# A change to a kernel

A Trainium2 kernel in raw Bass for eight cores. Each change is traced through the code before it is run; then its result is given, and at the end why.

## The inputs

From the reference program:

~~~python
kernel_name = 'mk_seq_postln_d1_jaxref_2048_2bb85c'
def setup_inputs(seed: int = 0):
    np.random.seed(seed)
    _w = jnp.asarray
    def _L0_attn_setup():
        import jax, jax.numpy as jnp
        import numpy as np
        DIM = 2048
        B, T = (8, 2048)
        def _layernorm(x, g, b, eps=1e-05):
            m = jnp.mean(x, axis=-1, keepdims=True)
            v = jnp.mean(jnp.square(x - m), axis=-1, keepdims=True)
            return (x - m) / jnp.sqrt(v + eps) * g + b
        def _shift(x):
            return jnp.pad(x[:, :-1, :], ((0, 0), (1, 0), (0, 0)))
        key = jax.random.key(seed)
        ks = jax.random.split(key, 16)
        d = DIM
        s = 0.02
        inp = {'x': jax.random.normal(ks[0], (B, T, d), dtype=jnp.float32), 'ln1_g': jnp.ones((d,), jnp.float32), 'ln1_b': jnp.zeros((d,), jnp.float32), 'ln2_g': jnp.ones((d,), jnp.float32), 'ln2_b': jnp.zeros((d,), jnp.float32), 'tm_w': jnp.zeros((d,), jnp.float32), 'tm_u': jnp.zeros((d,), jnp.float32), 'tm_mu_r': jax.random.uniform(ks[1], (d,), jnp.float32), 'tm_mu_k': jax.random.uniform(ks[2], (d,), jnp.float32), 'tm_mu_v': jax.random.uniform(ks[3], (d,), jnp.float32), 'tm_Wr': jax.random.normal(ks[4], (d, d), jnp.float32) * s, 'tm_Wk': jax.random.normal(ks[5], (d, d), jnp.float32) * s, 'tm_Wv': jax.random.normal(ks[6], (d, d), jnp.float32) * s, 'tm_Wout': jax.random.normal(ks[7], (d, d), jnp.float32) * s, 'cm_mu_r': jax.random.uniform(ks[8], (d,), jnp.float32), 'cm_mu_k': jax.random.uniform(ks[9], (d,), jnp.float32), 'cm_Wr': jax.random.normal(ks[10], (d, d), jnp.float32) * s, 'cm_Wk': jax.random.normal(ks[11], (d, d), jnp.float32) * s, 'cm_Wv': jax.random.normal(ks[12], (d, d), jnp.float32) * s}
        return inp
    _L0_attn_in = _L0_attn_setup()
    def _L0_ffn_setup():
        import jax, jax.numpy as jnp
        import numpy as np
        B, S, D_IN, D_OUT = (4, 2048, 2048, 2048)
        EPS = 1e-10
        key = jax.random.key(seed)
        kx, kw, kb = jax.random.split(key, 3)
        x = jax.random.normal(kx, (B, S, D_IN), dtype=jnp.float32)
        weight = jax.random.normal(kw, (D_OUT, D_IN), dtype=jnp.float32) * 0.02
        bias = jax.random.normal(kb, (D_OUT,), dtype=jnp.float32) * 0.02
        return {'x': x, 'weight': weight, 'bias': bias}
    _L0_ffn_in = _L0_ffn_setup()
    _d = {
        "L0_attn_x": _L0_attn_in["x"],
        "L0_attn_ln1_g": _L0_attn_in["ln1_g"],
        "L0_attn_ln1_b": _L0_attn_in["ln1_b"],
        "L0_attn_ln2_g": _L0_attn_in["ln2_g"],
        "L0_attn_ln2_b": _L0_attn_in["ln2_b"],
        "L0_attn_tm_w": _L0_attn_in["tm_w"],
        "L0_attn_tm_u": _L0_attn_in["tm_u"],
        "L0_attn_tm_mu_r": _L0_attn_in["tm_mu_r"],
        "L0_attn_tm_mu_k": _L0_attn_in["tm_mu_k"],
        "L0_attn_tm_mu_v": _L0_attn_in["tm_mu_v"],
        "L0_attn_tm_Wr": _L0_attn_in["tm_Wr"],
        "L0_attn_tm_Wk": _L0_attn_in["tm_Wk"],
        "L0_attn_tm_Wv": _L0_attn_in["tm_Wv"],
        "L0_attn_tm_Wout": _L0_attn_in["tm_Wout"],
        "L0_attn_cm_mu_r": _L0_attn_in["cm_mu_r"],
        "L0_attn_cm_mu_k": _L0_attn_in["cm_mu_k"],
        "L0_attn_cm_Wr": _L0_attn_in["cm_Wr"],
        "L0_attn_cm_Wk": _L0_attn_in["cm_Wk"],
        "L0_attn_cm_Wv": _L0_attn_in["cm_Wv"],
        "L0_ffn_weight": _L0_ffn_in["weight"],
        "L0_ffn_bias": _L0_ffn_in["bias"],
    }
    _x0 = _d["L0_attn_x"]
    _d["L0_attn_x"] = jax.random.normal(jax.random.fold_in(jax.random.key(seed), 1), (4, 2048, 2048), dtype=_x0.dtype)
    del _x0
    return _d
~~~

## The kernel

This version passes the check below. Parts that the changes do not touch are left out, as marked.

~~~python
import math
import numpy as np
import concourse.bass as bass
import concourse.mybir as mybir
# ... lines 5 to 10 stand in the diff
D = 2048
CH = 16
# ... lines 13 to 22 stand in the diff
V_G1, V_B1, V_G2, V_B2, V_U, V_MU, V_CMU, V_FB, V_MASK = 0, 1, 2, 3, 4, 5, 8, 10, 11
def _f32(x):
    return np.float32(x)
def unit_order():
    head = [("r", 0), ("k", 0), ("v", 0), ("r", 1), ("k", 1), ("v", 1), ("r", 2)]
    order = [(w, s, b) for b in range(3) for w, s in head]
    for s in range(2, SL):
# ... lines 30 to 40 left out
ORDER = unit_order()
U = {key: i for i, key in enumerate(ORDER)}
ON_ACT = ("r", "k", "ck", "cr")
def eviction_counts():
    act, dve, counts = 0, 0, {}
    for key in ORDER:
        if key[0] in ON_ACT:
            act += 1
            counts[key] = act
        else:
            dve += 1
# ... lines 52 to 77 stand in the diff
    holder = {}
    for i, key in enumerate(keys):
        j = slots[i]
        count[j] = count.get(j, 0) + 1
        use.append(16 * count[j])
        prev.append(last_unit[holder[j]] + 1 if j in holder else 0)
        holder[j] = key
    return keys, slots, use, prev
LOADS, SLOT, LANDED, FREE_AT = load_plan()
LOAD = {key: i for i, key in enumerate(LOADS)}
# ... lines 88 to 98 left out
def lo_of(stage, b):
    if b:
        return 0
    return 1 if stage in ("r", "k", "v", "o") else 2
def build_program():
    nc = bass.Bass("TRN2", target_bir_lowering=False)
    xB = nc.dram_tensor("xB", [3, 128, CH, XP], F32, kind="ExternalInput").ap()
    wt = {w: nc.dram_tensor(f"wt_{w}", [SL, 128, CH, 128], F32, kind="ExternalInput").ap()
# ... lines 107 to 142 stand in the diff
    be = at("be", [128, 2, 344], F32, o_); o_ += 2752
    ones = at("ones", [128, 128], F32, o_); o_ += 512
    vec = at("vec", [128, 12, CH], F32, o_); o_ += 768
    ush = at("ush", [128, CH], F32, o_); o_ += 64
    absacc = at("absacc", [128, 32], F32, o_); o_ += 128
    absacc1 = at("absacc1", [128, 1], F32, o_); o_ += 32
    theta = at("theta", [128, 1], F32, o_); o_ += 32
    scale_t = at("scale_t", [128, 1], F32, o_); o_ += 32
# ... lines 151 to 156 left out
    fx1 = at("fx1", [128, 3, 2], F32, o_); o_ += 32
    fx2 = at("fx2", [128, 3, 2], F32, o_); o_ += 32
# ... lines 159 to 163 left out
    ps = [nc.alloc_psum_tensor(f"ps{i}", [128, 512], F32) for i in range(8)]
    P_SUM, P_SQ = 6, 7
    def sem(name):
        return nc.alloc_semaphore(name)
    s_vec, s_ones, s_con = sem("s_vec"), sem("s_ones"), sem("s_con")
    s_sx = [sem(f"s_sx{i}") for i in range(8)]
    s_xa = [sem(f"s_xa{i}") for i in range(4)]
    s_xp = [sem(f"s_xp{i}") for i in range(8)]
    s_w = [sem(f"s_w{i}") for i in range(16)]
    s_mm, s_ea, s_ed = sem("s_mm"), sem("s_ea"), sem("s_ed")
    s_sq1, s_st1, s_st = sem("s_sq1"), sem("s_st1"), sem("s_st")
    s_msq, s_var, s_rs, s_ab = sem("s_msq"), sem("s_var"), sem("s_rs"), sem("s_ab")
    s_ln = sem("s_ln")
    s_y, s_z = sem("s_y"), sem("s_z")
    s_a1, s_l1, s_fix1, s_fx = sem("s_a1"), sem("s_l1"), sem("s_fix1"), sem("s_fx")
    s_v1 = sem("s_v1")
    s_ff = [sem("s_ff0"), sem("s_ff1")]
    s_abs, s_thm, s_th, s_scr = sem("s_abs"), sem("s_thm"), sem("s_th"), sem("s_scr")
    s_tern = sem("s_tern")
# ... lines 183 to 195 stand in the diff
        return x4h[s0 // 8][:, b, s0 % 8:s0 % 8 + n, :]
    def x4c(b, s):
        return x4h[s // 8][:, b, s % 8, :]
    def bcast(row, n, c0, c1_):
        return row[:, c0:c1_].unsqueeze(1).to_broadcast([128, n, c1_ - c0])
# ... lines 201 to 210 left out
    def z_count(n):
        return 8 * (n + 1) if n < 3 else 24 + 4 * (n - 2)
    def ln_cols(n):
        if n < 3:
# ... lines 215 to 220 stand in the diff
            if n >= 1:
                e.wait_ge(s_st1, 16 * (n - 1) + 2 * (g + 1))
            e.dma_start(out=sx[:, g, :, :], in_=xB[n, :, 2 * g:2 * g + 2, :]).then_inc(s_sx[g], 16)
        def load_xa(n, g):
            q = 8 * n + g
            if q >= 4:
                e.wait_ge(s_l1, 6 * (q - 3))
                if q - 4 < 8:
                    e.wait_ge(s_fix1, q - 3)
            e.dma_start(out=xa[:, q % 4, :, :], in_=xB[n, :, 2 * g:2 * g + 2, :]).then_inc(s_xa[q % 4], 16)
# ... lines 231 to 248 left out
        for h in range(32):
            if h >= 2:
                e.wait_ge(s_abs, h - 1)
            e.dma_start(out=ff_dst(h), in_=half(h)).then_inc(s_ff[h % 2], 16)
        e.wait_ge(s_abs, 32)
        def tern_load(t):
            if t >= 2:
                e.wait_ge(s_tern, t - 1)
# ... lines 257 to 299 stand in the diff
        def load(i):
# ... lines 301 to 316 stand in the diff
        done = 0
        for cst, mu, nj, gi, bi in ((c1, V_MU, 3, V_G1, V_B1), (c2, V_CMU, 2, V_G2, V_B2)):
            g_bc = vec[:, gi:gi + 1, :].to_broadcast([128, nj, CH])
            b_bc = vec[:, bi:bi + 1, :].to_broadcast([128, nj, CH])
# ... lines 321 to 330 left out
        for g in range(8):
            kk = slice(2 * g, 2 * g + 2)
# ... lines 333 to 335 left out
            if g >= 1:
                e.wait_ge(s_fix1, g)
            e.tensor_mul(fx1[:, :, :], zc, c1["mug"][:, :, kk]).then_inc(s_fx, 1)
            e.tensor_mul(fx2[:, :, :], zq, c1["ng"][:, :, kk]).then_inc(s_fx, 1)
            e.wait_ge(s_fx, f + 1)
            e.tensor_add(fx1[:, :, :], fx1[:, :, :], c1["mub"][:, :, kk]).then_inc(s_fx, 1)
            e.wait_ge(s_fx, f + 2)
            e.tensor_add(fx2[:, :, :], fx2[:, :, :], c1["nb"][:, :, kk]).then_inc(s_fx, 1)
            e.wait_ge(s_fx, f + 4)
            e.tensor_scalar(fx2[:, :, :], fx2[:, :, :], vec[:, V_MASK, 0:1], None, ALU.mult).then_inc(s_fx, 1)
# ... lines 346 to 352 stand in the diff
            i += 1
        def fix2(j, out, gate, value, done_sem, f):
# ... lines 355 to 363 left out
            e.tensor_scalar(gx2[:, :], gx2[:, :], vec[:, V_MASK, 0:1], None, ALU.mult).then_inc(s_gx, 1)
# ... lines 365 to 367 left out
        e.wait_ge(s_z, z_count(3))
        e.tensor_copy(zs[:, :, :], X[:, 0, 1:17, 2:4]).then_inc(s_zs, 1)
# ... lines 370 to 381 left out
    def tensor_prog(e):
        def ln1_stats(n):
            e.wait_ge(s_ab, n)
            for g in range(8):
                q = 8 * n + g
                e.wait_ge(s_sx[g], 16 * (n + 1))
                for c in range(2):
                    mm = e.matmul(ps[P_SUM][:, 0:343], ones[:, :], sx[:, g, c, 0:343],
                                  start=(g == 0 and c == 0), stop=(g == 7 and c == 1))
                mm.then_inc(s_st1, 1)
                e.wait_ge(s_sq1, q + 1)
                for c in range(2):
                    mm = e.matmul(ps[P_SQ][:, 0:343], ones[:, :], sqt[:, q % 2, c, 0:343],
                                  start=(g == 0 and c == 0), stop=(g == 7 and c == 1))
                mm.then_inc(s_st1, 1)
        def ln_stats(n):
            c0, _ = ln_cols(n)
            e.wait_ge(s_ab, n)
            e.wait_ge(s_sf, 2 * (n - 3) + 1)
            e.matmul(ps[P_SUM][:, c0:343], ones[:, :], S[S_SET[n]][:, 0, c0:343],
                     start=True, stop=True).then_inc(s_st, 1)
            e.wait_ge(s_sf, 2 * (n - 3) + 2)
            e.matmul(ps[P_SQ][:, c0:343], ones[:, :], S2[S_SET[n]][:, 0, c0:343],
                     start=True, stop=True).then_inc(s_st, 1)
        def unit(w, s, b):
            key = (w, s, b)
# ... lines 408 to 416 stand in the diff
            if w == "o" and first:
                e.wait_ge(s_ed, EV[("v", 15, b)])
            if w == "cr" and first:
# ... lines 420 to 422 left out
            if w == "cv" and first:
                e.wait_ge(s_ea, EV[("ck", 15, b)])
            if w == "ck" and first and b == 0:
                e.wait_ge(s_fk, 1)
            for k in range(CH):
                if w == "r" and first:
                    if b == 0 and k % 2 == 0:
                        e.wait_ge(s_fix1, k // 2 + 1)
                    elif b:
# ... lines 432 to 434 left out
                if w == "ck" and first and b:
                    e.wait_ge(s_lk, 16 * b + k + 1)
# ... lines 437 to 443 stand in the diff
                    rhs = Xh[:, b, k + 1, W + lo:2 * W]
                else:
                    rhs = Xh[:, b, k, lo:W]
                mm = e.matmul(bank(key)[:, lo:W], lhs[:, k, :], rhs,
                              start=(k == 0), stop=(k == CH - 1))
            mm.then_inc(s_mm, 1)
        e.wait_ge(s_ones, 1)
        ln1_stats(0)
        ln1_stats(1)
        for i, key in enumerate(ORDER):
# ... lines 454 to 480 stand in the diff
        def square1(n, g):
            q = 8 * n + g
            e.wait_ge(s_sx[g], 16 * (n + 1))
            if q >= 2:
                e.wait_ge(s_st1, 2 * (q - 1))
            e.activation(sqt[:, q % 2, :, 0:343], sx[:, g, :, 0:343], AF.Square).then_inc(s_sq1, 1)
        def math(n):
            c0, c1_ = ln_cols(n)
            a, bt = al[:, n % 2, c0:c1_], be[:, n % 2, c0:c1_]
            wait_sum(e, n)
            if n >= 2:
                e.wait_ge(s_z, z_count(n - 2))
            e.activation(bt, ps[P_SUM][:, c0:c1_], AF.Square).then_inc(s_msq, 1)
            e.wait_ge(s_var, n + 1)
            e.activation(a, a, AF.Ln, bias=_f32(EPS_LN)).then_inc(s_ln, 1)
            e.wait_ge(s_ln, n + 1)
            e.activation(a, a, AF.Exp, bias=_f32(0.0), scale=_f32(-0.5)).then_inc(s_rs, 1)
# ... lines 498 to 510 left out
        def evict(w, s, b):
            key = (w, s, b)
            lo = lo_of(w, b)
            e.wait_ge(s_mm, U[key] + 1)
            if w in ("r", "k") and s >= 1:
                e.wait_ge(s_ed, EV[("v", s - 1, b)])
            if w == "cr" and s >= 1:
                e.wait_ge(s_ed, EV[("cv", s - 1, b)])
            if w == "k":
                e.activation(s_t[:, b, lo:W], bank(key)[:, lo:W], AF.Sigmoid,
                             bias=ush[:, s:s + 1]).then_inc(s_ea, 1)
            elif w in ("r", "cr"):
                e.activation(r_t[:, b, lo:W], bank(key)[:, lo:W], AF.Sigmoid).then_inc(s_ea, 1)
            else:
                i = U[key] - U[("ck", 0, 0)]
                e.activation(tmp[:, i % 2, lo:W], bank(key)[:, lo:W], AF.Relu).then_inc(s_rl, 1)
                e.wait_ge(s_rl, i + 1)
                e.wait_ge(s_lr, 16 * b + s + 1)
                if b == 0 and s == 0:
                    e.wait_ge(s_zs, 1)
                e.activation(Xh[:, b, s + 1, W + lo:2 * W], tmp[:, i % 2, lo:W],
                             AF.Square).then_inc(s_ea, 1)
        def square(n, p, src, last):
            lo = ln_cols(n)[0] - 1
            e.wait_ge(s_ed, EV[last])
            if p == 0:
                if n in S_PREV:
                    e.wait_ge(s_st, 2 * (S_PREV[n] - 2))
                dst = S2[S_SET[n]]
            else:
                f = FOLD[(n, p)]
                if f >= 2:
                    e.wait_ge(s_fQ, f - 1)
# ... lines 544 to 555 stand in the diff
                         scale=c2["mug"][:, j, k:k + 1]).then_inc(s_a2, 1)
# ... lines 557 to 565 stand in the diff
            square1(0, g)
        math(0)
# ... lines 568 to 571 left out
        math(1)
        e.wait_ge(s_ones, 2)
        for n in (1, 2):
            b = n - 1
            for g in range(8):
# ... lines 577 to 587 left out
                elif g == 6:
                    evict("r", 2, b)
            if n == 1:
                math(2)
        for key in (("r", 0), ("k", 0), ("r", 1), ("k", 1), ("r", 2)):
            evict(*key, 2)
        for s in range(2, SL):
            for w in "rk":
# ... lines 596 to 643 stand in the diff
                if s % 2 == 0 and s >= 2:
                    square3(b, s - 1)
        for b in range(3):
            for s in range(SL - TAIL, SL):
# ... lines 648 to 654 stand in the diff
                for k in range(16):
# ... lines 656 to 667 stand in the diff
                    x3(2, 2 * (s - 8) + 1)
        math(11)
    def vector_prog(e):
        def math(n):
            c0, c1_ = ln_cols(n)
            a, bt = al[:, n % 2, c0:c1_], be[:, n % 2, c0:c1_]
            wait_sq(e, n)
            e.wait_ge(s_msq, n + 1)
            e.scalar_tensor_tensor(a, bt, -1.0, ps[P_SQ][:, c0:c1_], ALU.mult,
                                   ALU.add).then_inc(s_var, 1)
            e.wait_ge(s_rs, n + 1)
            e.scalar_tensor_tensor(bt, ps[P_SUM][:, c0:c1_], -1.0, a, ALU.mult,
                                   ALU.mult).then_inc(s_ab, 1)
        def normalize(n, q, src, size):
            c0, c1_ = ln_cols(n)
            e.wait_ge(s_ab, n + 1)
            e.tensor_mul(src, src, bcast(al[:, n % 2, :], size, c0, c1_)).then_inc(s_y, 1)
            e.wait_ge(s_y, q + 1)
            e.tensor_add(src, src, bcast(be[:, n % 2, :], size, c0, c1_)).then_inc(s_z, 1)
# ... lines 687 to 690 left out
        def lerp1(n, g):
            q = 8 * n + g
            lo = lo_of("r", n)
            e.wait_ge(s_z, q + 1)
            for c in range(2):
                k = 2 * g + c
                for j in range(3):
# ... lines 698 to 704 stand in the diff
            key = ("v", s, b)
            lo = lo_of("v", b)
            i = EV[key] - 1
            e.wait_ge(s_mm, U[key] + 1)
            e.wait_ge(s_ea, max(EV[("k", s, b)], EV[("r", s, b)]))
            e.tensor_mul(tmp[:, i % 2, lo:W], bank(key)[:, lo:W], s_t[:, b, lo:W]).then_inc(s_v1, 1)
            e.wait_ge(s_v1, i + 1)
            e.tensor_mul(mb[:, s, W * b + lo:W * b + W], tmp[:, i % 2, lo:W],
                         r_t[:, b, lo:W]).then_inc(s_ed, 1)
        def absum(h):
            e.wait_ge(s_ff[h % 2], 16 * (h // 2 + 1))
            e.reduce_sum(absacc[:, h:h + 1], ffst[:, h % 2, :], AX.X,
                         apply_absolute_value=True).then_inc(s_abs, 1)
        def tern(t):
            e.wait_ge(s_ff[t % 2], 16 * (16 + t // 2 + 1))
            if t >= 2:
                e.wait_ge(s_wts[t % 2], 16 * (t // 2))
# ... lines 722 to 731 stand in the diff
            cc = slice(1 + lo, 343)
            sum_t, sq_t = S[S_SET[n]], S2[S_SET[n]]
            if p == 1:
                if n in S_PREV:
                    e.wait_ge(s_st, 2 * (S_PREV[n] - 2))
                e.tensor_add(sum_t[:, :, cc], prev, cur).then_inc(s_fS, 1)
            else:
                e.wait_ge(s_fS, FOLD[(n, p - 1)] + 1)
                e.tensor_add(sum_t[:, :, cc], sum_t[:, :, cc], cur).then_inc(s_fS, 1)
                e.wait_ge(s_fQ, FOLD[(n, p - 1)] + 1)
            e.wait_ge(s_sq, SQI[(n, p)] + 1)
            e.tensor_add(sq_t[:, :, cc], sq_t[:, :, cc], sqt[:, f % 2, :, cc]).then_inc(s_fQ, 1)
# ... lines 744 to 751 left out
            e.tensor_add(sq_t[:, 0, cc], sq_t[:, 0, cc], sq_t[:, 1, cc]).then_inc(s_sf, 1)
# ... lines 753 to 763 stand in the diff
                e.wait_ge(s_ed, EV[("o", 2 * p + 1, b)])
                fold(3 + b, p, X[:, b, 2 * p + 1:2 * p + 3, 1 + lo:343],
                     X[:, b, 2 * p - 1:2 * p + 1, 1 + lo:343])
        def z2(b, g):
# ... lines 768 to 779 stand in the diff
            e.wait_ge(s_a2, m + 1)
            if j == 0:
                e.wait_ge(s_mm, U[("o", 15, b)] + 1)
                dst = mb[:, k, W * b + lo:W * b + W]
            else:
                if b == 0:
                    e.wait_ge(s_zs, 1)
                if k:
                    e.wait_ge(s_lr, 16 * b + k)
                dst = Xh[:, b, k, lo:W]
# ... lines 790 to 827 stand in the diff
        e.wait_ge(s_con, 8)
        for n in range(3):
            math(n)
            z1(n, 0)
            for g in range(8):
# ... lines 833 to 837 left out
                if n >= 1 and g == 5:
# ... lines 839 to 871 stand in the diff
                if b == 2 and s < 9:
# ... lines 873 to 898 stand in the diff
                evict_cv(s, b)
                if s % 2 == 0 and s >= 2:
                    fold4(6, "cv", b, s // 2 - 1)
        for b in range(3):
            for s in range(SL - TAIL, SL):
# ... lines 904 to 914 left out
            fold4(6, "cv", b, 7)
            fold_end(6 + b)
        for b in range(3):
            n = 8 + b
            for s in range(SL):
# ... lines 920 to 928 stand in the diff
        math(11)
        for g in range(4):
            z3(11, 2, g)
    with nc.Block() as block:
        @block.sync
        def _(e):
            sync_prog(e)
        @block.scalar
        def _(e):
            scalar_prog(e)
        @block.vector
        def _(e):
            vector_prog(e)
        @block.tensor
        def _(e):
            tensor_prog(e)
        @block.gpsimd
        def _(e):
# ... lines 947 to 954 left out
def kernel(**inp):
# ... lines 956 to 968 left out
    for c in range(8):
# ... lines 970 to 976 left out
        for i in range(3):
            xb[i, :, :, 0:W + 1] = xt[W * i:W * i + W + 1].reshape(W + 1, CH, 128).transpose(2, 1, 0)
        v = vecs.copy()
        v[:, V_MASK, :] = float(half)
        in_maps.append({"xB": xb, "vecs": v, **weights})
    res = run_bass_kernel_spmd(nc, in_maps, core_ids=list(range(8)))
# ... lines 983 to 988 stand in the diff
~~~

## The check

Each version is built for the chip and then run in the instruction-level simulator with its race detector on. The run must end, and the outputs must be finite and agree with the reference within bounds. A version can fail by a data race, a semaphore race, a deadlock, NaN or inf, wrong values, a read of memory that it has not written, or a refusal by the build. The simulator fills memory that was never written with NaN and refuses most reads of bytes that still belong to an earlier tile. The race detector takes semaphore waits and drains, with what follows from them, as order. Queue order serves between TensorE's matmuls and transposes, except in the row-tile case below; on another engine it does not order a compute instruction's write after an earlier compute instruction's read, whatever the distance. It also counts as data races, when nothing orders them, two engines on one PSUM bank and 32-partition quadrant, reads included; two matmuls from different row tiles of one tiling mode into one bank and quadrant; and two Pool instructions in which different Q7 cores both read or both write the same 16 partitions, the cores being counted from each operand's start partition. A wait on an engine's compute instruction covers its earlier compute instructions. Most reads of SBUF or PSUM bytes last written under another tensor's name are refused, padding included.

## Change 1, to the kernel above

~~~diff
--- before.py
+++ after.py
@@ -5,6 +5,7 @@
 from concourse.bass_utils import run_bass_kernel_spmd
 F32 = mybir.dt.float32
 BF16 = mybir.dt.bfloat16
+FP8 = mybir.dt.float8e4
 AF = mybir.ActivationFunctionType
 ALU = mybir.AluOpType
 AX = mybir.AxisListType
@@ -13,10 +14,10 @@
 SL = 16
 W = 342
 T = 3 * W
-XP = 352
+XP = 344
 EARLY = 7
 TAIL = 3
-FF1 = 24
+FF1 = 20
 C_SHIFT = float(-math.log(float(np.float32(1e-8))))
 EPS_LN = 1e-5
 FFN_EPS = 1e-10
@@ -52,26 +53,28 @@
             counts[key] = dve
     return counts
 EV = eviction_counts()
+MPOS = {"k": 0, "v": 1, "r": 2}
+def load_key(w, s, b):
+    return (w, s // 2) if w == "f8" else (w, s)
 def load_plan():
-    keys = []
-    for w, s, b in ORDER:
-        key = (w, s, b) if w == "f8" else (w, s)
+    keys, last_unit = [], {}
+    for i, unit in enumerate(ORDER):
+        key = load_key(*unit)
         if key not in keys:
             keys.append(key)
-    last_unit = {}
-    for i, (w, s, b) in enumerate(ORDER):
-        last_unit[(w, s, b) if w == "f8" else (w, s)] = i
+        last_unit[key] = i
     ring1 = [7 + i for i in range(7)]
-    n_rkv = 48
-    o_first = [ring1[(n_rkv + i) % 7] for i in range(7)]
-    by_o = o_first + [0, 1, 2, 3, 4, 5, 6, 14, 15]
-    ring4 = [j for j in by_o if 8 <= j <= 13] + [14]
+    freed = [ring1[i % 7] for i in range(41, 48)]
+    by_o = freed[:5] + list(range(7)) + freed[5:] + [14, 15]
+    ring4 = [j for j in by_o if 8 <= j <= 14]
     slots = []
     for i, key in enumerate(keys):
         if key[0] in "rkv":
             slots.append(ring1[i % 7])
         elif key[0] in ("o", "ck"):
             slots.append(by_o[key[1]])
+        elif key == ("f8", 7):
+            slots.append(15)
         else:
             slots.append(ring4[(i - 80) % 7])
     count, use, prev = {}, [], []
@@ -107,36 +110,37 @@
           for w in ("r", "k", "v", "o", "ck", "cr", "cv")}
     wtf = nc.dram_tensor("wt_ffn", [SL, 128, CH, 128], F32, kind="ExternalInput").ap()
     vec_d = nc.dram_tensor("vecs", [128, 12, CH], F32, kind="ExternalInput").ap()
-    outB = nc.dram_tensor("outB", [3, 128, CH, W], F32, kind="ExternalOutput").ap()
+    outB = nc.dram_tensor("outB", [3, 128, CH, XP], F32, kind="ExternalOutput").ap()
     x1s = nc.dram_tensor("x1s", [3, 128, CH, XP], F32, kind="Internal").ap()
-    wts = nc.dram_tensor("wts", [SL, 128, CH, 128], BF16, kind="Internal").ap()
+    wts = nc.dram_tensor("wts", [SL // 2, 128, 2, CH, 128], FP8, kind="Internal").ap()
     B0 = (nc.sbuf_base + 31) // 32 * 32
     def at(name, shape, dtype, o):
         end = B0 + o + int(np.prod(shape[1:])) * mybir.dt.size(dtype)
         assert end <= nc.sbuf_top, (name, end)
         return nc.alloc_sbuf_tensor_at(name, shape, dtype, offset=B0 + o)
     mb = at("mb", [128, CH, T], BF16, 0)
-    M = at("M", [128, 3, CH, T], BF16, 32832)
-    sx = at("sx", [128, 8, 2, XP], F32, 10304)
-    X = at("X", [128, 3, 17, 344], F32, 32832)
-    Xh = at("Xh", [128, 3, 17, 688], BF16, 32832)
-    x4h = [at("x4lo", [128, 3, 8, W], F32, 0), at("x4hi", [128, 3, 8, W], F32, 103040)]
-    GRID = 103104
+    M = at("M", [128, 3, 3, CH, XP], BF16, 33024)
+    sx = at("sx", [128, 8, 2, XP], F32, 10816)
+    X = at("X", [128, 3, 17, XP], F32, 33024)
+    Xh = at("Xh", [128, 3, 17, 2 * XP], BF16, 33024)
+    x4h = [at("x4a", [128, 3, 8, XP], F32, 103200), at("x4b", [128, 3, 8, XP], F32, 0)]
+    GRID = 103456
     wsl = [at(f"wsl{j}", [128, CH, 128], BF16, GRID + 4096 * j) for j in range(16)]
+    w8 = [at(f"w8_{j}", [128, 2, CH, 128], FP8, GRID + 4096 * j) for j in range(16)]
     RS = GRID + 14 * 4096
-    r_t = at("r_t", [128, 3, 344], F32, RS + 3 * 1376)
-    s_t = at("s_t", [128, 3, 344], F32, RS)
+    r_t = at("r_t", [128, 3, XP], F32, RS + 3 * 1376)
+    s_t = at("s_t", [128, 3, XP], F32, RS)
     XIN = RS + 6 * 1376
     xa = at("xa", [128, 4, 2, XP], F32, XIN)
-    xp = at("xp", [128, 8, 344], F32, XIN)
+    xp = at("xp", [128, 8, XP], F32, XIN)
     ffst = at("ffst", [128, 2, 1024], F32, XIN)
-    ffsc = at("ffsc", [128, 1024], BF16, XIN + 8192)
+    ffsc = at("ffsc", [128, 1024], FP8, XIN + 8192)
+    w_t = at("w_t", [128, 2, 1024], FP8, XIN + 9216)
     o_ = XIN + 11264
     aT_at = o_
     aT = at("aT", [128, 4, 344], F32, o_); o_ += 5504
     tmp = at("tmp", [128, 2, 344], F32, o_); o_ += 2752
-    sqt = at("sqt", [128, 2, 2, 344], F32, o_)
-    w_t = at("w_t", [128, 2, 1024], BF16, o_); o_ += 5504
+    sqt = at("sqt", [128, 2, 2, 344], F32, o_); o_ += 5504
     S_at = [(o_, o_ + 2752), (aT_at, aT_at + 2752)]
     o_ += 5504
     al = at("al", [128, 2, 344], F32, o_); o_ += 2752
@@ -183,13 +187,26 @@
     s_wts = [sem("s_wts0"), sem("s_wts1")]
     s_sq, s_fS, s_fQ, s_sf = sem("s_sq"), sem("s_fS"), sem("s_fQ"), sem("s_sf")
     s_x1s = [[sem(f"s_x1s{b}{g}") for g in range(4)] for b in range(3)]
+    s_xo = [[sem(f"s_xo{b}{g}") for g in range(4)] for b in range(3)]
+    s_x4 = [[sem(f"s_x4_{b}{g}") for g in range(4)] for b in range(3)]
     s_zs, s_halo = sem("s_zs"), sem("s_halo")
     s_a2, s_lk, s_lr, s_gx = sem("s_a2"), sem("s_lk"), sem("s_lr"), sem("s_gx")
     s_fk, s_fr = sem("s_fk"), sem("s_fr")
     s_rl = sem("s_rl")
-    s_t1, s_t2 = sem("s_t1"), sem("s_t2")
+    s_t1, s_pre = sem("s_t1"), sem("s_pre")
     s_x3b, s_x3f = sem("s_x3b"), sem("s_x3f")
     s_out = [sem(f"s_out{g}") for g in range(4)]
+    def mix_step(b, s):
+        if s < 4 and b:
+            return [(b, 1, 8 + 2 * s), (b, 1, 9 + 2 * s)]
+        if 4 <= s < 12 and b < 2:
+            return [(b + 1, 0, 2 * s - 8), (b + 1, 0, 2 * s - 7)]
+        if s >= 12 and b < 2:
+            return [(b + 1, 1, 2 * s - 24), (b + 1, 1, 2 * s - 23)]
+        return []
+    MIX = [(0, j, k) for j in range(2) for k in range(16)]
+    MIX += [key for b in range(3) for s in range(SL) for key in mix_step(b, s)]
+    MIXI = {key: i for i, key in enumerate(MIX)}
     def bank(key):
         return ps[U[key] % 6]
     def x4(b, s0, n):
@@ -215,6 +232,13 @@
             return 0, 343
         b = n % 3
         return 1 + lo_of("o" if n < 6 else "f8", b), 343
+    CVS = [key for key in ORDER if key[0] == "cv"]
+    def x1_load(e, i):
+        _, s, b = CVS[i]
+        if i >= 8:
+            e.wait_ge(s_pre, i - 7)
+        e.wait_ge(s_x1s[b][s // 4], 16)
+        e.dma_start(out=xp[:, i % 8, :], in_=x1s[b, :, s, :]).then_inc(s_xp[i % 8], 16)
     def sync_prog(e):
         e.dma_start(out=vec[:, :, :], in_=vec_d).then_inc(s_vec, 16)
         def load_sx(n, g):
@@ -257,43 +281,37 @@
             e.dma_start(out=ff_dst(t), in_=half(t)).then_inc(s_ff[t % 2], 16)
         def tern_store(t):
             e.wait_ge(s_tern, t + 1)
-            e.dma_start(out=wts[t // 2, :, 8 * (t % 2):8 * (t % 2) + 8, :],
+            e.dma_start(out=wts[t // 4, :, t // 2 % 2, 8 * (t % 2):8 * (t % 2) + 8, :],
                         in_=w_t[:, t % 2, :].rearrange("p (a q) -> p a q", q=128)
                         ).then_inc(s_wts[t % 2], 16)
         tern_load(0)
         tern_load(1)
         for t in range(FF1):
             tern_store(t)
-            if t + 2 < FF1:
-                tern_load(t + 2)
-        p = 0
+            tern_load(t + 2)
         for b in range(3):
-            for s in range(SL):
-                if p >= 8:
-                    e.wait_ge(s_ed, EV[("o", (p - 8) % SL, (p - 8) // SL)])
-                e.dma_start(out=xp[:, p % 8, 0:343], in_=xB[b, :, s, 0:343]).then_inc(s_xp[p % 8], 16)
-                p += 1
-        e.wait_ge(s_ed, EV[("o", 15, 2)])
-        tern_load(FF1)
-        tern_load(FF1 + 1)
+            e.wait_ge(s_mm, U[("kvv"[b], 15, 2)] + 1)
+            for g in range(4):
+                e.dma_start(out=X[:, b, 4 * g + 1:4 * g + 5, :],
+                            in_=xB[b, :, 4 * g:4 * g + 4, :]).then_inc(s_xo[b][g], 16)
         for t in range(FF1, 32):
             tern_store(t)
             if t + 2 < 32:
                 tern_load(t + 2)
-        cvs = [key for key in ORDER if key[0] == "cv"]
-        for i, (_, s, b) in enumerate(cvs):
-            if i >= 4:
-                e.wait_ge(s_ed, EV[cvs[i - 4]])
-            e.dma_start(out=xp[:, i % 4, 0:343], in_=xB[b, :, s, 0:343]).then_inc(s_xp[i % 4], 16)
-            e.wait_ge(s_x1s[b][s // 4], 16)
-            e.dma_start(out=xp[:, 4 + i % 4, lo_of("cv", b):W],
-                        in_=x1s[b, :, s, lo_of("cv", b):W]).then_inc(s_xp[4 + i % 4], 16)
+        for g in range(4):
+            e.wait_ge(s_mm, U[("ck", max(k for k in range(SL) if SLOT[LOAD[("ck", k)]] <= 7)
+                               if g < 2 else 15, 2)] + 1)
+            for b in range(3):
+                e.dma_start(out=x4(b, 4 * g, 4), in_=xB[b, :, 4 * g:4 * g + 4, :]).then_inc(s_x4[b][g], 16)
+            if g == 1:
+                for i in range(8):
+                    x1_load(e, i)
+        for i in range(8, 48):
+            x1_load(e, i)
         for b in range(3):
-            lo = lo_of("f8", b)
             for g in range(4):
                 e.wait_ge(s_z, z_count(8 + b) + g + 1)
-                e.dma_start(out=outB[b, :, 4 * g:4 * g + 4, lo:W],
-                            in_=x4(b, 4 * g, 4)[:, :, lo:W]).then_inc(s_out[g], 16)
+                e.dma_start(out=outB[b, :, 4 * g:4 * g + 4, :], in_=x4(b, 4 * g, 4)).then_inc(s_out[g], 16)
         for g in range(4):
             e.wait_ge(s_out[g], 48)
     def pool_prog(e):
@@ -301,16 +319,20 @@
             w, s = LOADS[i][0], LOADS[i][1]
             if FREE_AT[i]:
                 e.wait_ge(s_mm, FREE_AT[i])
-            if w == "o" and s >= 7:
-                e.wait_ge(s_mm, U[("v", 15, 2)] + 1)
-            if w == "o" and s >= 14:
+            j = SLOT[i]
+            if w == "o" and j < 7:
+                e.wait_ge(s_mm, U[("r", 15, 2)] + 1)
+            if w == "o" and j >= 14:
                 e.wait_ge(s_ed, EV[("v", 15, 2)])
             if w == "f8":
-                e.wait_ge(s_wts[0], 16 * (s + 1))
-                e.wait_ge(s_wts[1], 16 * (s + 1))
-            src = wts[s] if w == "f8" else wt[w][s]
-            j = SLOT[i]
-            e.dma_start(out=wsl[j][:, :, :], in_=src).then_inc(s_w[j], 16)
+                e.wait_ge(s_wts[0], 32 * (s + 1))
+                e.wait_ge(s_wts[1], 32 * (s + 1))
+                if j == 15:
+                    e.wait_ge(s_ed, EV[("cv", 15, 2)])
+                e.dma_start(out=w8[j][:, :, :, :], in_=wts[s]).then_inc(s_w[j], 16)
+            else:
+                e.dma_start(out=wsl[j][:, :, :], in_=wt[w][s]).then_inc(s_w[j], 16)
+        e.wait_ge(s_sx[4], 16)
         for i in range(EARLY):
             load(i)
         e.wait_ge(s_vec, 16)
@@ -346,7 +368,9 @@
             f += 5
             e.wait_ge(s_fx, f)
             e.wait_ge(s_l1, 6 * (g + 1))
-            e.tensor_add(M[:, :, kk, 2], fx1[:, :, :], fx2[:, :, :]).then_inc(s_fix1, 1)
+            for j in range(3):
+                add = e.tensor_add(M[:, MPOS["rkv"[j]], 0, kk, 2], fx1[:, j, :], fx2[:, j, :])
+            add.then_inc(s_fix1, 1)
         i = EARLY
         while LOADS[i] != ("ck", 0):
             load(i)
@@ -408,9 +432,9 @@
             u = U[key]
             if u >= 6:
                 e.wait_ge(s_ea if ORDER[u - 6][0] in ON_ACT else s_ed, EV[ORDER[u - 6]])
-            li = LOAD[key if w == "f8" else (w, s)]
+            li = LOAD[load_key(w, s, b)]
             e.wait_ge(s_w[SLOT[li]], LANDED[li])
-            lhs = wsl[SLOT[li]]
+            lhs = w8[SLOT[li]][:, s % 2, :, :] if w == "f8" else wsl[SLOT[li]][:, :, :]
             lo = lo_of(w, b)
             c0, c1_ = W * b + lo, W * b + W
             first = s == 0
@@ -437,7 +461,7 @@
                 if w == "f8" and first:
                     e.wait_ge(s_x3b, 16 * b + k + 1)
                 if w in ("r", "k", "v"):
-                    rhs = M[:, "rkv".index(w), k, c0:c1_]
+                    rhs = M[:, MPOS[w], b, k, lo:W]
                 elif w in ("o", "ck"):
                     rhs = mb[:, k, c0:c1_]
                 elif w == "cv":
@@ -454,27 +478,27 @@
             unit(*key)
             if i == EARLY - 1:
                 ln1_stats(2)
-            if key == ("v", 9, 2):
+            if key == ("k", 8, 0):
                 e.wait_ge(s_abs, 33)
                 e.wait_ge(s_ab, 3)
                 e.matmul(ps[P_SUM][:, 0:1], ones[:, :], absacc1[:, :],
                          start=True, stop=True).then_inc(s_thm, 1)
                 e.wait_ge(s_th, 1)
-            if key == ("o", 1, 1):
+            if key == ("o", 3, 1):
                 ln_stats(3)
-            if key == ("o", 1, 2):
+            if key == ("o", 3, 2):
                 ln_stats(4)
-            if key == ("ck", 1, 0):
+            if key == ("ck", 3, 0):
                 ln_stats(5)
-            if key == ("cr", SL - TAIL, 1):
+            if key == ("cr", SL - TAIL + 1, 1):
                 ln_stats(6)
-            if key == ("cr", SL - TAIL, 2):
+            if key == ("cr", SL - TAIL + 1, 2):
                 ln_stats(7)
-            if key == ("f8", 1, 0):
+            if key == ("f8", 3, 0):
                 ln_stats(8)
-            if key == ("f8", 1, 1):
+            if key == ("f8", 3, 1):
                 ln_stats(9)
-            if key == ("f8", 1, 2):
+            if key == ("f8", 3, 2):
                 ln_stats(10)
         ln_stats(11)
     def scalar_prog(e):
@@ -544,12 +568,11 @@
                 dst = sqt[:, f % 2, :, :]
             e.activation(dst[:, :, 1 + lo:343], src, AF.Square).then_inc(s_sq, 1)
         def scaled2(b, j, k):
-            m = 32 * b + 16 * j + k
+            m = MIXI[(b, j, k)]
             lo = lo_of("ck", b)
             e.wait_ge(s_z, z_count(2 + b) + k // 4 + 1)
             if m >= 4:
-                mm = m - 4
-                bb, jj, kk = mm // 32, mm // 16 % 2, mm % 16
+                bb, jj, kk = MIX[m - 4]
                 e.wait_ge(s_lr if jj else s_lk, 16 * bb + kk + 1)
             e.activation(aT[:, m % 4, lo:W], X[:, b, k + 1, lo + 1:343], AF.Identity,
                          bias=vec[:, V_B2, k:k + 1],
@@ -557,9 +580,9 @@
         def x3(b, k):
             lo = lo_of("f8", b)
             e.wait_ge(s_z, z_count(5 + b) + k // 4 + 1)
-            e.activation(Xh[:, b, k, lo:W], x4c(b, k)[:, lo:W], AF.Copy).then_inc(s_x3b, 1)
+            e.activation(Xh[:, b, k, lo:W], x4c(b, k)[:, 1 + lo:343], AF.Copy).then_inc(s_x3b, 1)
             e.wait_ge(s_x3b, 16 * b + k + 1)
-            e.activation(x4c(b, k)[:, lo:W], x4c(b, k)[:, lo:W], AF.Identity,
+            e.activation(x4c(b, k)[:, 1 + lo:343], x4c(b, k)[:, 1 + lo:343], AF.Identity,
                          bias=vec[:, V_FB, k:k + 1]).then_inc(s_x3f, 1)
         e.wait_ge(s_vec, 16)
         for g in range(8):
@@ -596,48 +619,35 @@
                 if (w, s) != ("r", 2):
                     for b in range(3):
                         evict(w, s, b)
-        e.wait_ge(s_wts[0], 16 * (FF1 // 2))
-        e.wait_ge(s_wts[1], 16 * (FF1 // 2))
         for b in range(3):
-            lo = lo_of("o", b)
             for s in range(SL):
                 if s % 2:
                     p = s // 2
-                    square(3 + b, p, X[:, b, 2 * p + 1:2 * p + 3, 1 + lo:343], ("o", s, b))
+                    square(3 + b, p, X[:, b, 2 * p + 1:2 * p + 3, 1 + lo_of("o", b):343], ("o", s, b))
                 if s % 4 == 3:
                     g = s // 4
-                    e.dma_start(out=x1s[b, :, 4 * g:4 * g + 4, lo:W],
-                                in_=X[:, b, 4 * g + 1:4 * g + 5, 1 + lo:343]).then_inc(s_x1s[b][g], 16)
-                if b == 1 and s == 3:
-                    math(3)
+                    e.dma_start(out=x1s[b, :, 4 * g:4 * g + 4, :],
+                                in_=X[:, b, 4 * g + 1:4 * g + 5, :]).then_inc(s_x1s[b][g], 16)
+                if b and s == 4:
+                    math(2 + b)
                 if b == 1 and s >= 9:
                     scaled2(0, 0, s - 9)
                 if b == 2 and s < 9:
                     scaled2(0, 0, 7 + s)
                 if b == 2 and s >= 9:
                     scaled2(0, 1, s - 9)
-                if b == 2 and s == 5:
-                    math(4)
         for k in range(7, 16):
             scaled2(0, 1, k)
-        for s in range(SL):
-            evict("ck", s, 0)
-            scaled2(1, 0, s)
-            if s == 3:
-                math(5)
-        for k in range(16):
-            scaled2(1, 1, k)
-            evict("ck", k, 1)
-        for k in range(16):
-            scaled2(2, 0, k)
-        for s in range(SL):
-            scaled2(2, 1, s)
-            evict("ck", s, 2)
-        e.wait_ge(s_wts[0], 16 * 16)
-        e.wait_ge(s_wts[1], 16 * 16)
+        for b in range(3):
+            for s in range(SL):
+                evict("ck", s, b)
+                if b == 0 and s == 3:
+                    math(5)
+                for key in mix_step(b, s):
+                    scaled2(*key)
         def square3(b, s):
             lo = lo_of("cv", b)
-            square(6 + b, s // 2, x4(b, s - 1, 2)[:, :, lo:W], ("cv", s, b))
+            square(6 + b, s // 2, x4(b, s - 1, 2)[:, :, 1 + lo:343], ("cv", s, b))
         for s in range(SL - TAIL):
             for b in range(3):
                 evict("cr", s, b)
@@ -648,7 +658,7 @@
                 evict("cr", s, b)
                 if s % 2 == 0:
                     square3(b, s - 1)
-                if b >= 1 and s == SL - TAIL:
+                if b >= 1 and s == SL - TAIL + 1:
                     math(5 + b)
             square3(b, SL - 1)
             if b >= 1:
@@ -656,12 +666,12 @@
                     x3(b - 1, k)
         def square5(b, s):
             lo = lo_of("f8", b)
-            square(9 + b, s // 2, x4(b, s - 1, 2)[:, :, lo:W], ("f8", s, b))
+            square(9 + b, s // 2, x4(b, s - 1, 2)[:, :, 1 + lo:343], ("f8", s, b))
         for b in range(3):
             for s in range(SL):
                 if s % 2:
                     square5(b, s)
-                if s == 3:
+                if s == 4:
                     math(8 + b)
                 if b == 0 and s >= 8:
                     x3(2, 2 * (s - 8))
@@ -698,7 +708,7 @@
                     m = (2 * q + c) * 3 + j
                     e.wait_ge(s_a1, m + 1)
                     e.scalar_tensor_tensor(
-                        M[:, j, k, W * n + lo:W * n + W], xa[:, q % 4, c, lo:W],
+                        M[:, MPOS["rkv"[j]], n, k, lo:W], xa[:, q % 4, c, lo:W],
                         c1["ng"][:, j, k:k + 1], aT[:, m % 4, lo:W],
                         ALU.mult, ALU.add).then_inc(s_l1, 1)
         def evict_v(s, b):
@@ -722,10 +732,10 @@
             if t >= 1:
                 e.wait_ge(s_tern, t)
             e.tensor_scalar(ffsc[:, :], ffst[:, t % 2, :], -1.0, theta[:, 0:1],
-                            ALU.mult, ALU.is_gt).then_inc(s_scr, 1)
+                            ALU.mult, ALU.is_gt, saturate=False).then_inc(s_scr, 1)
             e.wait_ge(s_scr, t + 1)
             e.scalar_tensor_tensor(w_t[:, t % 2, :], ffst[:, t % 2, :], theta[:, 0:1], ffsc[:, :],
-                                   ALU.is_gt, ALU.subtract).then_inc(s_tern, 1)
+                                   ALU.is_gt, ALU.subtract, saturate=False).then_inc(s_tern, 1)
         def fold(n, p, cur, prev):
             f = FOLD[(n, p)]
             lo = ln_cols(n)[0] - 1
@@ -753,11 +763,10 @@
         def evict_o(s, b):
             key = ("o", s, b)
             lo = lo_of("o", b)
-            p = 16 * b + s
-            e.wait_ge(s_xp[p % 8], 16 * (p // 8 + 1))
+            e.wait_ge(s_xo[b][s // 4], 16)
             e.wait_ge(s_mm, U[key] + 1)
             e.tensor_add(X[:, b, s + 1, 1 + lo:343], bank(key)[:, lo:W],
-                         xp[:, p % 8, 1 + lo:343]).then_inc(s_ed, 1)
+                         X[:, b, s + 1, 1 + lo:343]).then_inc(s_ed, 1)
         def fold2(b, p):
             lo = lo_of("o", b)
             if p >= 1:
@@ -768,12 +777,14 @@
             lo = lo_of("o", b)
             if b and g == 0:
                 e.wait_ge(s_z, z_count(2 + b))
+                for gg in range(4):
+                    e.wait_ge(s_x1s[b][gg], 16)
                 e.tensor_copy(X[:, b, 1:17, 0], X[:, b - 1, 1:17, 342]).then_inc(s_halo, 1)
             e.wait_ge(s_x1s[b][g], 16)
             e.wait_ge(s_sq, SQI[(3 + b, 7)] + 1)
             normalize(3 + b, z_count(2 + b) + g, X[:, b, 4 * g + 1:4 * g + 5, 1 + lo:343], 4)
         def lerp2(b, j, k):
-            m = 32 * b + 16 * j + k
+            m = MIXI[(b, j, k)]
             lo = lo_of("ck", b)
             if b:
                 e.wait_ge(s_halo, b)
@@ -790,38 +801,44 @@
             e.scalar_tensor_tensor(dst, X[:, b, k + 1, lo:W], c2["ng"][:, j, k:k + 1],
                                    aT[:, m % 4, lo:W], ALU.mult,
                                    ALU.add).then_inc(s_lr if j else s_lk, 1)
-        cvs = {key: i for i, key in enumerate(k_ for k_ in ORDER if k_[0] == "cv")}
+        def preadd(i):
+            _, s, b = CVS[i]
+            lo = lo_of("cv", b)
+            e.wait_ge(s_x4[b][s // 4], 16)
+            e.wait_ge(s_xp[i % 8], 16 * (i // 8 + 1))
+            e.tensor_add(x4c(b, s)[:, 1 + lo:343], x4c(b, s)[:, 1 + lo:343],
+                         xp[:, i % 8, 1 + lo:343]).then_inc(s_pre, 1)
         def evict_cv(s, b):
             key = ("cv", s, b)
             lo = lo_of("cv", b)
-            i = cvs[key]
+            i = CVS.index(key)
+            if i == 0:
+                preadd(0)
             e.wait_ge(s_mm, U[key] + 1)
             e.wait_ge(s_ea, EV[("cr", s, b)])
             e.tensor_mul(tmp[:, i % 2, lo:W], bank(key)[:, lo:W], r_t[:, b, lo:W]).then_inc(s_t1, 1)
-            e.wait_ge(s_xp[4 + i % 4], 16 * (6 + i // 4 + 1))
+            if i + 1 < len(CVS):
+                preadd(i + 1)
+            e.wait_ge(s_pre, i + 1)
             e.wait_ge(s_t1, i + 1)
-            e.tensor_add(tmp[:, i % 2, lo:W], tmp[:, i % 2, lo:W],
-                         xp[:, 4 + i % 4, lo:W]).then_inc(s_t2, 1)
-            e.wait_ge(s_xp[i % 4], 16 * (6 + i // 4 + 1))
-            e.wait_ge(s_t2, i + 1)
-            e.tensor_add(x4c(b, s)[:, lo:W], tmp[:, i % 2, lo:W],
-                         xp[:, i % 4, 1 + lo:343]).then_inc(s_ed, 1)
+            e.tensor_add(x4c(b, s)[:, 1 + lo:343], x4c(b, s)[:, 1 + lo:343],
+                         tmp[:, i % 2, lo:W]).then_inc(s_ed, 1)
         def fold4(n, w, b, p):
             lo = lo_of(w, b)
             if p >= 1:
                 e.wait_ge(s_ed, EV[(w, 2 * p + 1, b)])
-                fold(n + b, p, x4(b, 2 * p, 2)[:, :, lo:W], x4(b, 2 * p - 2, 2)[:, :, lo:W])
+                fold(n + b, p, x4(b, 2 * p, 2)[:, :, 1 + lo:343], x4(b, 2 * p - 2, 2)[:, :, 1 + lo:343])
         def z3(n, b, g):
             lo = lo_of("f8", b)
             e.wait_ge(s_sq, SQI[(n, 7)] + 1)
-            normalize(n, z_count(n - 1) + g, x4(b, 4 * g, 4)[:, :, lo:W], 4)
+            normalize(n, z_count(n - 1) + g, x4(b, 4 * g, 4)[:, :, 1 + lo:343], 4)
         def evict_f8(s, b):
             key = ("f8", s, b)
             lo = lo_of("f8", b)
             e.wait_ge(s_mm, U[key] + 1)
             e.wait_ge(s_x3f, 16 * b + s + 1)
-            e.scalar_tensor_tensor(x4c(b, s)[:, lo:W], bank(key)[:, lo:W], scale_t[:, 0:1],
-                                   x4c(b, s)[:, lo:W], ALU.mult, ALU.add).then_inc(s_ed, 1)
+            e.scalar_tensor_tensor(x4c(b, s)[:, 1 + lo:343], bank(key)[:, lo:W], scale_t[:, 0:1],
+                                   x4c(b, s)[:, 1 + lo:343], ALU.mult, ALU.add).then_inc(s_ed, 1)
         e.memset(ones[:, :], 1.0 / 2048.0).then_inc(s_ones, 1)
         e.wait_ge(s_vec, 16)
         e.tensor_scalar_add(ush[:, :], vec[:, V_U, :], C_SHIFT).then_inc(s_ones, 1)
@@ -839,33 +856,35 @@
                     evict_v(1, n - 1)
         evict_v(0, 2)
         evict_v(1, 2)
+        t = 0
         for s in range(2, SL):
             for b in range(3):
                 evict_v(s, b)
-            if s < 9:
-                for h in range(5 * (s - 2), min(5 * (s - 1), 32)):
-                    absum(h)
-            if s == 9:
-                e.wait_ge(s_abs, 32)
-                e.reduce_sum(absacc1[:, :], absacc[:, :], AX.X,
-                             apply_absolute_value=False).then_inc(s_abs, 1)
-                e.wait_ge(s_thm, 1)
-                e.tensor_scalar_mul(scale_t[:, :], ps[P_SUM][:, 0:1], 1.0 / 2048.0).then_inc(s_th, 1)
-                e.wait_ge(s_th, 1)
-                e.tensor_scalar(theta[:, :], scale_t[:, :], 0.5, 0.5 * FFN_EPS,
-                                ALU.mult, ALU.add).then_inc(s_th, 1)
-                e.wait_ge(s_th, 2)
-            if s >= 10:
-                for t in range(4 * (s - 10), 4 * (s - 9)):
+                if s < 8:
+                    for h in range(6 * (s - 2) + 2 * b, min(6 * (s - 2) + 2 * b + 2, 32)):
+                        absum(h)
+                if s >= 9 and t < FF1:
                     tern(t)
+                    t += 1
+                if s == 7 and b == 2:
+                    e.wait_ge(s_abs, 32)
+                    e.reduce_sum(absacc1[:, :], absacc[:, :], AX.X,
+                                 apply_absolute_value=False).then_inc(s_abs, 1)
+                if s == 8 and b == 0:
+                    e.wait_ge(s_thm, 1)
+                    e.tensor_scalar_mul(scale_t[:, :], ps[P_SUM][:, 0:1], 1.0 / 2048.0).then_inc(s_th, 1)
+                    e.wait_ge(s_th, 1)
+                    e.tensor_scalar(theta[:, :], scale_t[:, :], 0.5, 0.5 * FFN_EPS,
+                                    ALU.mult, ALU.add).then_inc(s_th, 1)
+                    e.wait_ge(s_th, 2)
         for b in range(3):
             for s in range(SL):
                 evict_o(s, b)
                 if s % 2 and s >= 3:
                     fold2(b, s // 2 - 1)
-                if b == 1 and s == 3:
-                    math(3)
-                if b == 1 and s in (4, 6, 8, 10):
+                if b and s == 4:
+                    math(2 + b)
+                if b == 1 and s in (5, 7, 9, 11):
                     z2(0, s // 2 - 2)
                 if b == 1 and s >= 9:
                     lerp2(0, 0, s - 9)
@@ -873,26 +892,25 @@
                     lerp2(0, 0, 7 + s)
                 if b == 2 and s >= 9:
                     lerp2(0, 1, s - 9)
-                if b == 2 and s == 5:
-                    math(4)
             fold2(b, 7)
             fold_end(3 + b)
         for k in range(7, 16):
             lerp2(0, 1, k)
-        for g in range(4):
-            z2(1, g)
-        for k in range(16):
-            lerp2(1, 0, k)
-            if k == 3:
-                math(5)
-        for k in range(16):
-            lerp2(1, 1, k)
-        for g in range(4):
-            z2(2, g)
-        for j in range(2):
-            for k in range(16):
-                lerp2(2, j, k)
-        for t in range(FF1, 32):
+        for b in range(2):
+            for g in range(4):
+                z2(1 + b, g)
+            for s in range(4, SL):
+                for key in mix_step(b, s):
+                    lerp2(*key)
+                if b == 0 and s == 8:
+                    math(5)
+                if b == 1 and s == 11:
+                    for t in range(FF1, FF1 + 6):
+                        tern(t)
+            for s in range(4):
+                for key in mix_step(b + 1, s):
+                    lerp2(*key)
+        for t in range(FF1 + 6, 32):
             tern(t)
         for s in range(SL - TAIL):
             for b in range(3):
@@ -920,9 +938,9 @@
                 evict_f8(s, b)
                 if s % 2 and s >= 3:
                     fold4(9, "f8", b, s // 2 - 1)
-                if s == 3:
+                if s == 4:
                     math(n)
-                if s in (4, 6, 8, 10):
+                if s in (5, 7, 9, 11):
                     z3(n, (b + 2) % 3, s // 2 - 2)
             fold4(9, "f8", b, 7)
             fold_end(9 + b)
@@ -983,6 +1001,6 @@
     out = np.empty((4, 2048, D), dtype=np.float32)
     for c, r in enumerate(res.results):
         b, half = c // 2, c % 2
-        o = np.asarray(r["outB"]).transpose(0, 3, 2, 1).reshape(T, D)
+        o = np.asarray(r["outB"])[:, :, :, 1:W + 1].transpose(0, 3, 2, 1).reshape(T, D)
         out[b, half * 1024:(half + 1) * 1024, :] = o[2:T]
     return out
~~~

### Trace

1. The hunks in the diff's order.
- Constants: FP8 is added, XP goes 352→344, FF1 24→20. Load plan: `MPOS`, `load_key`, f8 keyed by s // 2, new `by_o` and `ring4`, f8 key 7 in slot 15.
- Tensors: outB is XP wide, wts is FP8 in pairs, M is [w][b][k][XP], X moves to 33024, x4a is at 103200 and x4b at 0, `w8` aliases `wsl`, `w_t` moves under `xp`.
- Semaphores and order: s_xo, s_x4 and s_pre are new, s_t2 goes; `mix_step`, `MIX`, `CVS` and `x1_load` are new.
- Sync: o's inputs load straight into X, x4 is preloaded from xB, x1s goes through xp, full-row stores.
- Pool: slot-based waits, `w8` loads, a wait on s_sx[4], the M fix split in three.
- PE: f8 weights from `w8`, threshold matmul moved to ("k", 8, 0), stats moved.
- ACT: x4 columns shifted by one, s_wts waits removed, ck/mix loop merged, math moved.
- DVE: M writes, FP8 tern, evict_o in place, `preadd`, absum/threshold/tern moved, lerp2 order by `mix_step`, math moved. Host: slice 1:W+1.

2. Does the layout close? M is 3·3·16·344·2 = 99072 bytes, 33024..132096, in blocks k 33024..66048, v 66048..99072, r 99072..132096. X is 3·17·344·4 = 70176, ending at 103200. x4a ends at 103200 + 33024 = 136224. Slot 0 starts at 103456, slot 6 ends at 132128 and slot 7 at 136224, so x4a covers slots 0..7 and M reaches slots 0..6. x4b is 0..33024, over mb (32832 bytes) and ending where X begins. The grid moves by only 352 bytes, small growth. Nothing here conflicts by itself.

3. Are X's direct loads guarded? X b0 is 33024..56416 in block k and waits ("k", 15, 2); b1 ends at 79808 in v and waits ("v", 15, 2); b2 reaches 103200, 4128 bytes into r, and waits v as well. That needs r before v. The ACT order `for w in "rk"` and the head ("r", "k", "v") agree with it; the rest of ORDER is left out. o loads with `j < 7` wait for ("r", 15, 2), which frees the r block.

4. Slots: i = 41..47 gives `freed` = [13, 7, 8, 9, 10, 11, 12], so `by_o` = [13, 7, 8, 9, 10, 0..6, 11, 12, 14, 15] and `ring4` = [13, 8, 9, 10, 11, 12, 14]. ck's last slot of 7 or less is k = 11 (slot 6); x4a waits for it, and later weights avoid slots 0..7. Slot 15 for f8 key 7 waits `s_ed` of ("cv", 15, 2), the last reader of r_t there. Closed.

5. FP8 weights: store t goes to wts[t // 4], half t // 2 % 2. Key s needs t up to 4s+3, two even and two odd stores per key, and `32 * (s + 1)` on each semaphore is that. The values -1, 0, 1 are exact in fp8. Closed.

6. Threshold. PE after ("k", 8, 0): `e.wait_ge(s_abs, 33)`, `e.wait_ge(s_ab, 3)`, matmul, then `e.wait_ge(s_th, 1)`. absum runs 6 per s from 2 to 7: s = 7 covers h = 30, 31, and the 33rd increment is at s == 7, b == 2, after v 7 is evicted. So s_abs reaches 33. The first s_th increment is under `if s == 8 and b == 0:`, which stands after `evict_v(s, b)` in the same trip. `evict_v(8, 0)` waits `s_mm` for U[("v", 8, 0)] + 1. Can PE get there? It stands at s_th ≥ 1 directly after ("k", 8, 0). If ("v", 8, 0) follows ("k", 8, 0), PE waits for DVE and DVE waits for PE. The head has k before v for every s, but the s ≥ 2 part of ORDER is left out, so this is very likely, not proved.

7. o stage: ACT at `if b and s == 4: math(2 + b)` comes before scaled2 of that s, and DVE's math(2 + b) at s == 4 comes before lerp2 of that s. With b = 2, ACT has issued scaled2(0, 0, 7..10) before math(4), and DVE needs the same four before its math(4). They match. Stats come after ("o", 3, b), and fold_end(2 + b) precedes on DVE. Closed.

8. Mix stage, by hand. After `scaled2(0, 1, 15)` ACT has given s_a2 = 32 (MIXI 0..31). ACT then runs b = 0: evict ck 0, 1, 2, 3; `mix_step(0, s)` is empty for s < 4 with b = 0. At s == 3 it enters `math(5)`: it squares into bt, increments s_msq, then `e.wait_ge(s_var, n + 1)`, that is s_var ≥ 6. The sixth s_var increment is DVE's own math(5).
DVE after lerp2(0, 1, 15): z2(1, 0..3), then `for s in range(4, SL)`: s = 4 gives lerp2(1, 0, 0) and lerp2(1, 0, 1). lerp2(1, 0, 0) has m = MIXI[(1, 0, 0)] = 32 and `e.wait_ge(s_a2, m + 1)` = 33. DVE's math(5) stands at `if b == 0 and s == 8:`, ten lerps later.
Who gives s_a2 = 33? Only `scaled2(1, 0, 0)` on ACT, in trip s = 4, after its math(5).

9. Could either side slip past? s_a2 is incremented only in scaled2, s_var only in DVE's math, and both engines wait in program order. ACT holds s_var ≥ 6 before scaled2(1, 0, 0); DVE holds s_a2 ≥ 33 before math(5). In the earlier text ACT issued scaled2(1, 0, 0..3) and then math(5), with DVE's math(5) after lerp k = 3, so the places met. Now ACT's is at s == 3 and DVE's at s == 8. This is a cycle on every schedule, from printed lines only. ck 4 of b = 0 is then never evicted, and PE stalls as its six banks fill.

10. Removed s_wts waits: `w_t` is now XIN+9216..11264, under xp[6] (8256..9632) and xp[7] (9632..11008). `x1_load` for i < 8 waits s_x1s and the sync queue waits s_mm of ck, but nothing there waits s_wts for stores 30 and 31. tern(31) waits only for store 29. The Trainium skill's DMA page says the ordering available to an author is the completion semaphore, so this is an unordered write after read. It lies behind ("ck", 11, 2), which step 9 never lets run.

11. Remaining: `preadd` runs after both its loads (s_x4, s_xp), and evict_cv waits `s_pre` ≥ i + 1 and s_t1. The halo copy waits all four s_x1s of b before it writes column 0. outB's columns 0 and 343 come from the xB load under the x4 names. These close.

12. Weighing: the cycle of step 9 is certain; that of step 6, if ORDER keeps k before v, stops the run even sooner and in the same way. The w_t/xp race of step 10 is later and is not reached. The forecast is that the run stops with ACT, DVE and PE waiting on each other.

Verdict before the run: it deadlocks (chance of passing: 2 in 100).

### Result

The version deadlocked.

~~~text
DeadlockException: Deadlock detected!
simulate(): machine quiescent with 5 timeline(s) still parked — deadlock:
  Core 0: DVE waits for PE, PE waits for DVE.
  Core 0: DVE is stuck at I-3068 (EventSemaphore, just before kernel.py:720): s_mm (Sem139) is 76 and must be >= 79. PE I-6695 (Matmult, kernel.py:471) would add 1, but comes 18 instructions after I-6677, where PE is stuck; 307 more instructions would add to it.
  Core 0: PE is stuck at I-6677 (EventSemaphore, just before kernel.py:471): s_th (Sem161) is 0 and must be >= 1. DVE I-3074 (TensorScalarPtr, kernel.py:875) would add 1, but comes 6 instructions after I-3068, where DVE is stuck; 1 more instruction would add to it.
  Core 0: ACT is stuck at I-1153 (EventSemaphore, just before kernel.py:544): s_mm (Sem139) is 76 and must be >= 77. PE I-6695 (Matmult, kernel.py:471) would add 1, but comes 18 instructions after I-6677, where PE is stuck; 307 more instructions would add to it.
  Core 0: SP is stuck at I-282 (EventSemaphore, just before kernel.py:284): s_tern (Sem163) is 0 and must be >= 1. DVE I-3096 (TensorScalarPtr, kernel.py:737) would add 1, but comes 28 instructions after I-3068, where DVE is stuck; 31 more instructions would add to it.
  Core 0: PL is stuck at I-12551 (EventSemaphore, just before kernel.py:334): s_mm (Sem139) is 76 and must be >= 78. PE I-6695 (Matmult, kernel.py:471) would add 1, but comes 18 instructions after I-6677, where PE is stuck; 307 more instructions would add to it.
~~~

## Trying a fix

Step 6 found it: DVE's `s_mm` ≥ 79 is ("v", 8, 0), PE's `s_th` wait stands at 76, after ("k", 8, 0). That wait must follow v. Steps 8 and 10 stand behind it: ACT's `math(5)` belongs after `scaled2(1, 0, 9)`; `xp` must await `s_wts`.

~~~diff
--- before.py
+++ after.py
@@ -305,4 +305,6 @@
                 e.dma_start(out=x4(b, 4 * g, 4), in_=xB[b, :, 4 * g:4 * g + 4, :]).then_inc(s_x4[b][g], 16)
             if g == 1:
+                e.wait_ge(s_wts[0], 16 * 16)
+                e.wait_ge(s_wts[1], 16 * 16)
                 for i in range(8):
                     x1_load(e, i)
@@ -479,5 +481,5 @@
             if i == EARLY - 1:
                 ln1_stats(2)
-            if key == ("k", 8, 0):
+            if key == ("v", 8, 0):
                 e.wait_ge(s_abs, 33)
                 e.wait_ge(s_ab, 3)
@@ -642,5 +644,5 @@
             for s in range(SL):
                 evict("ck", s, b)
-                if b == 0 and s == 3:
+                if b == 0 and s == 9:
                     math(5)
                 for key in mix_step(b, s):
~~~

PE finishes ("v", 8, 0) before it waits, so DVE evicts it and gives s_th. ACT gives s_a2 = 42 before its math(5), which is what DVE's ten lerps need. Each s_wts reaches 256 from sixteen stores, so the new waits end and free w_t for xp. No space or count changes. The remaining risk is a left-out line, chiefly DVE's math in the tail, whose partners on PE and ACT were moved. A pass is more likely than not. Chance of passing: 77 in 100.

The patched version passed the check.

The pass confirms that the three hunks together suffice; no run tested the second or third alone, and the patched version was not run on a chip. The second hunk cures the reported cycle. The `s_wts` waits may be more order than needed, so "`xp` must await" is too strong: stores and loads share SP's queue. The patch gives up an earlier threshold matmul and ACT `math(5)`; moving DVE's `math(5)` before its lerps would also pair the places.

## Why change 1 failed

The deciding rule is that each engine meets its waits in program order, so a count posted behind one wait cannot release the wait that holds it back. In the starting kernel PE waited after ("v", 9, 2), and DVE's threshold code followed the evictions of s = 9, so every unit it needed had been issued. A chip would hang too.

The trace in hindsight. Step 6 found the reported cycle. It rested on the left-out part of ORDER, and the result settles that part: k stands before v at s = 8.

Steps 8 and 9 describe a second cycle that the printed lines support: ACT needs s_var ≥ 6 while DVE needs s_a2 ≥ 33. It was not run, being behind the first; the patched version removes it. Step 12 rightly put step 6 sooner.

Step 10 is right that no semaphore wait orders `x1_load` after stores 30 and 31, but "unordered write after read" is too strong. Both are issued on SP's queue, and within one ring a later packet's write comes after an earlier packet's read; nothing is ordered across engines. No run shows a race there.

To carry over. When a wait in one engine's unit sequence is moved earlier, check that the engine posting the count needs no later unit of the waiting engine first. Where two engines run a paired routine amid a handshake, check that neither engine meets it before it has posted the counts that the other needs to reach its own place; within the slack of the buffers the places may differ.
